# A change to a kernel

A Trainium2 kernel in raw Bass. Each change is traced through the code before it is run; then its result is given, and at the end why.

## The inputs

From the reference program:

~~~python
kernel_name = 'mk_xattn_ffn_d1_seqx_r4_61f9c6'
~~~

The reference program's inputs, by name, type and shape:

~~~text
x: float32 [4, 1024, 256]
ctx_1024: float32 [4, 77, 256]
L0_xattn_Wq: float32 [256, 256]
L0_xattn_bq: float32 [256]
L0_xattn_Wk: float32 [256, 256]
L0_xattn_bk: float32 [256]
L0_xattn_Wv: float32 [256, 256]
L0_xattn_bv: float32 [256]
L0_xattn_Wo: float32 [256, 256]
L0_xattn_bo: float32 [256]
L0_ffn_w_fc: float32 [1024, 256]
L0_ffn_b_fc: float32 [1024]
L0_ffn_w_proj: float32 [256, 1024]
L0_ffn_b_proj: float32 [256]
~~~

## The kernel

This version passes the check below. Parts that the changes do not touch are left out, as marked.

~~~python
from contextlib import ExitStack
import concourse.bass as bass
from concourse import mybir
ALU = mybir.AluOpType
ACT = mybir.ActivationFunctionType
AX = mybir.AxisListType
F32 = mybir.dt.float32
BF16 = mybir.dt.bfloat16
I32 = mybir.dt.int32
P = 128
T = 512
S = T // P
EPS = 1e-5
TINY = 2.0 ** -126
EXP_MASK = 0x7F800000
MAGIC = 1.5 * 2.0 ** (23 - 3)
MAGIC_BF = 1.5 * 2.0 ** (7 - 3)
class Tile:
    def __init__(self, i, off):
        self.i, self.off = i, off
        self.n = 2 * i + off
        self.u = off % 2
        self.pair = i + off // 2
    @property
    def next(self):
        return Tile(self.i, self.off + 1)
    @property
    def prev(self):
        return Tile(self.i, self.off - 1)
    def at(self, d):
        return Tile(self.i, self.off + d)
class Near:
    def __init__(self, t, last):
        n = t.off if isinstance(t.i, int) else 2
        self.b2, self.b1, self.a1, self.a2 = n >= 2, n >= 1, n < last, n < last - 1
tile = Tile
def wait(eng, sem, value):
    if isinstance(value, int) and value <= 0:
        return
    eng.wait_ge(sem, value)
def wait_apart(eng, sem, value, passed):
    wait(eng, sem, value)
    if not isinstance(value, int):
        eng.sem_inc(passed, 1)
def by_block(v, mag):
    vb = v.rearrange("p (b k) -> p b k", k=32)
    return vb, mag.unsqueeze(2).to_broadcast([P, vb.shape[1], 32])
def add_magic(v, mag):
    vb, mb = by_block(v, mag)
    return vb, vb, mb, ALU.add
def sub_magic(v, mag, dst):
    vb, mb = by_block(v, mag)
    return dst.rearrange("p (b k) -> p b k", k=32), vb, mb, ALU.subtract
def xattn_ffn(nc, x, ctx_in, Wq, bq, Wk, bk, Wv, bv, Wo, bo, w_fc, b_fc, w_proj, b_proj, out):
    B, SEQ, D = x.shape
    KEYS = ctx_in.shape[1]
    H, DH = 16, 16
    HID = w_fc.shape[0]
    KC = D // P
    G = 2
    PAIRS = H // 2
    MAIN = 64
    SLOT = 16
    KP = MAIN + SLOT
    REST = KEYS - MAIN
    MC = HID // P
    NT = B * SEQ // T
    NB = D // 32
    assert (D, H * DH, T * 2, KC, MC) == (256, D, SEQ, 2, 8) and 0 < REST <= SLOT
    x_t = x.rearrange("b s d -> (b s) d").rearrange("(t p s) d -> t p s d", p=P, s=S)
    out_t = out.rearrange("b s d -> (b s) d").rearrange("(t p s) d -> t p s d", p=P, s=S)
    ctx_rows = ctx_in.rearrange("b k d -> (b k) d")
    CR = B * KEYS
    CONSTS = 10
    es = ExitStack()
    with es:
        def sb(name, shape, dt=F32):
            return es.enter_context(nc.sbuf_tensor(name, shape, dt))
        def sem(name):
            return es.enter_context(nc.semaphore(name))
# ... lines 81 to 135 left out
        def early(cols):
            at[0] += cols
            return x1[:, at[0] - cols:at[0]]
# ... lines 139 to 151 left out
        xq = sb("xq", [P, S * D], BF16)
# ... lines 153 to 158 left out
        ps = es.enter_context(nc.psum_tensor("ps", [P, 8, 512], F32))
# ... lines 160 to 206 left out
        s_mx = sem("max_ready")
# ... lines 208 to 220 left out
        s_qt2 = sem("xq_step")
        s_xq = sem("xq_ready")
        s_xqT = sem("xq_transposed")
        s_xqTc = sem("xqT_copied")
        s_f1 = sem("ffn1_done")
# ... lines 226 to 238 left out
        V_BANK = (PVV, MI, MI + 1, MI)
        BY_POOL, BY_DVE = ((0, 1), (1, 2), (2, 3), (3, 4), (6, 7), (7, 8)), ((4, 5), (5, 6))
        LAST_F2 = 2
        LAST_BY_POOL, LAST_BY_DVE = ((0, 2), (6, 7)), ((2, 4), (4, 6), (7, 8))
        first = Tile(0, 0)
        def load_x(act, t):
            wait_apart(act, s_xn1, t.n - 1, s_past_act)
            wait_apart(act, s_xb, t.n - 1, s_past_act)
            act.dma_start(x_in[:, t.u, :, :], x_t[t.n, :, :, :]).then_inc(s_x[t.u], 16)
        def load_v(sp, b, g):
            for n, v in enumerate((v_main, v_rest)):
                sp.dma_start(v_st[:, g, n * P:(n + 1) * P], v[:, b, g * P:(g + 1) * P]).then_inc(s_vst[g], 16)
        def stack_q(sp, t):
            wait_apart(sp, s_sa, 10 * (t.n - 1), s_past_sp)
            for r, (q, ready) in enumerate(((q_hi, s_qhi), (q_lo, s_qlo), (q_hi, s_qhi))):
                if r < 2:
                    wait_apart(sp, ready, 2 * t.n + 2, s_past_sp)
                for jj in range(4):
                    sp.dma_start(stack[32 * r:32 * r + 32, t.u, jj:PAIRS:4, :],
                                 q[32 * jj:32 * jj + 32, :, :]).then_inc(s_qst[t.u], 16)
        def stack_max(sp, t):
            wait_apart(sp, s_mTc, t.n + 1, s_past_sp)
            sp.dma_start(stack[96:98, t.u, :, :], maxT[:, :]).then_inc(s_mst[t.u], 16)
        QDMA, MDMA = 12 * 16, 16
        def sp_step(sp, t):
            near = Near(t, NT - 1)
            if near.a1:
                stack_q(sp, t.at(1))
            if near.a1 and t.u == 1:
                wait_apart(sp, s_pv, 10 * t.n + 5, s_past_sp)
                load_v(sp, t.pair + 1, 0)
            if near.a1:
                stack_max(sp, t.at(1))
            if near.a1 and t.u == 1:
                wait_apart(sp, s_pv, 10 * t.n + 10, s_past_sp)
                load_v(sp, t.pair + 1, 1)
        def pe_ffn1(pe, t, lo, hi):
            for m in range(lo, hi):
                wait(pe, s_gelu, 8 * t.n + m - 3)
                for k in range(KC):
                    i = nc.tensor.matmul(ps[:, m % 4, :], wfT[:, k, m, :], xqT[:, k, bass.ds(t.n * T, T)],
                                         start=(k == 0), stop=(k == KC - 1))
                i.then_inc(s_f1, 1)
        def pe_amaxT(pe, t):
            wait(pe, s_am, t.n + 1)
            wait(pe, s_pt, 3 * t.n - 2)
            for s in range(S):
                i = nc.tensor.transpose(ps[:, 4, s * P:(s + 1) * P], amax[:, s * P:(s + 1) * P], ident[:, :])
            i.then_inc(s_at, 1)
        def pe_magic(pe, t):
            wait(pe, s_pa, t.n + 1)
            wait(pe, s_mb, t.n)
            for s in range(S):
                i = nc.tensor.matmul(ps[:, 5, s * P:(s + 1) * P],
                                     pow_all[:, s, :], magic_eye[:, :],
                                     start=True, stop=True)
            i.then_inc(s_mr, 1)
        def pe_ffn2(pe, t, s):
            is_last = isinstance(t.n, int) and t.n == NT - 1
            if s == 0:
                wait(pe, s_addp, len(BY_POOL) * t.n + len(LAST_BY_POOL if is_last else BY_POOL))
                wait(pe, s_addd, len(BY_DVE) * t.n + len(LAST_BY_DVE if is_last else BY_DVE))
                if is_last:
                    wait(pe, s_gelu, MC * NT)
                else:
                    wait(pe, s_y, t.n)
            tok = slice(s * P, (s + 1) * P)
            dst = ps[:, (LAST_F2 if is_last else 6) + s // 2, (s % 2) * D:(s % 2) * D + D]
            for m in range(MC):
                nc.tensor.matmul(dst, hq[:, t.u, m, tok], wpT[:, m, :], start=(m == 0), stop=False)
            i = nc.tensor.matmul(dst, mag_hid[:, t.u, tok], neg_wsum[:, :], start=False, stop=True)
            if s == S - 1 or (is_last and s == 1):
                i.then_inc(s_f2, 1)
        def pe_step2(pe, t):
            near = Near(t, NT - 1)
            for s in range(S):
                if near.a2:
                    pe_ffn1(pe, t.at(2), 2 * s, 2 * s + 2)
                if near.b1:
                    pe_ffn2(pe, t.at(-1), s)
                if near.b1 and not near.b2 and s == 1:
                    wait(pe, s_mb, 2)
                    pe_xqT(pe, Tile(0, NT - 1), 16 * NT)
                if near.a1 and s == S - 2:
                    pe_amaxT(pe, t.at(1))
            if near.b1 and not near.b2:
                wait(pe, s_xqTc, NT)
            if near.a1:
                pe_magic(pe, t.at(1))
        def phase2_tensor(pe):
            t, last = Tile(0, 0), Tile(0, NT - 1)
            pe.wait_ge(s_exp, 10 * NT)
            pe.wait_ge(s_wc, 2)
            pe_ffn1(pe, t, 0, 2)
            pe.wait_ge(s_att, 2 * NT)
            pe_ffn1(pe, t, 2, 4)
            pe.wait_ge(s_x1, NT - 1)
            for s in range(S):
                pe_wo(pe, last, s)
            pe_ffn1(pe, t, 4, MC)
            pe.wait_ge(s_xqTc, NT - 2)
            pe_xqT(pe, last.prev, 16 * NT)
            pe_ffn1(pe, t.next, 0, 4)
            pe_amaxT(pe, t)
            pe_ffn1(pe, t.next, 4, MC)
            pe.wait_ge(s_xqTc, NT - 1)
            pe_magic(pe, t)
            pe.wait_ge(s_x1, NT)
            pe.wait_ge(s_ws, 1)
            steps(pe, pe_step2)
            for s in range(S):
                pe_ffn2(pe, last, s)
        def act_gelu(act, t, lo, hi):
            for m in range(lo, hi):
                wait(act, s_f1, 8 * t.n + m + 1)
                for parts, done in ((BY_POOL, s_addp), (BY_DVE, s_addd)):
                    for n, (lo, hi) in enumerate(parts):
                        if lo == m:
                            wait(act, done, len(parts) * (t.n - 2) + n + 1)
                nc.scalar.activation(hid[:, t.u, m, :], ps[:, m % 4, :], ACT.Gelu, bias=b_hid[:, m:m + 1]).then_inc(s_gelu, 1)
        def act_pow(act, t):
            wait(act, s_pt, 3 * t.n + 3)
            wait(act, s_mr, t.n)
            nc.scalar.activation(pow_all[:, :, :].rearrange("p s (b q) -> p s b q", q=4),
                                 pow_tok[:, :].rearrange("p (s b) -> p s b", s=S).unsqueeze(3).to_broadcast([P, S, 32, 4]), ACT.Copy).then_inc(s_pa, 1)
        def act_mag(act, t):
            wait(act, s_mr, t.n + 1)
            wait(act, s_f2, t.n - 1)
            nc.scalar.activation(mag_hid[:, t.u, :], ps[:, 5, :], ACT.Copy).then_inc(s_mb, 1)
        def act_step2(act, t):
            near = Near(t, NT - 1)
            if near.a2:
                act_gelu(act, t.at(2), 0, 6)
            if near.b1 and not near.b2:
                act_xqT(act, Tile(0, NT - 1))
            if near.a1:
                act_pow(act, t.at(1))
            if near.a2:
                act_gelu(act, t.at(2), 6, 8)
            if near.a1:
                act_mag(act, t.at(1))
        def phase2_scalar(act):
            t, last = Tile(0, 0), Tile(0, NT - 1)
            for s in range(S):
                act_xn2(act, last.prev, s)
            act.wait_ge(s_pv, 10 * NT)
            act_gelu(act, t, 0, MC)
            act_xqT(act, last.prev)
            act_gelu(act, t.next, 0, MC)
            act_pow(act, t)
            act_mag(act, t)
            for s in range(S):
                act_xn2(act, last, s)
            steps(act, act_step2)
        def dve_amax(dve, t):
            wait(dve, s_gelu, 8 * t.n + MC)
            wait(dve, s_at, t.n)
            nc.vector.tensor_reduce(amax, hid[:, t.u, :, :].rearrange("p m n -> p n m"), AX.X, ALU.max,
                                    apply_absolute_value=True).then_inc(s_am, 1)
        def dve_pow(dve, t):
            wait(dve, s_at, t.n + 1)
            wait(dve, s_pa, t.n)
            nc.vector.tensor_reduce(pow_tok[:, :], ps[:, 4, :].rearrange("p (b q) -> p b q", q=4),
                                    AX.X, ALU.max).then_inc(s_pt, 1)
            wait(dve, s_pt, 3 * t.n + 1)
            nc.vector.tensor_scalar(pow_tok[:, :], pow_tok[:, :], TINY, None, ALU.max).then_inc(s_pt, 1)
            wait(dve, s_pt, 3 * t.n + 2)
            nc.vector.tensor_scalar(pow_tok[:, :].bitcast(I32), pow_tok[:, :].bitcast(I32), EXP_MASK, None,
                                    ALU.bitwise_and).then_inc(s_pt, 1)
        def quantise_hid(eng, engine, t, lo, hi, done):
            wait(eng, s_mb, t.n + 1)
            wait(eng, s_f2, t.n - 1)
            engine.tensor_tensor(hq[:, t.u, lo:hi, :], hid[:, t.u, lo:hi, :],
                                 mag_hid[:, t.u, :].unsqueeze(1).to_broadcast([P, hi - lo, T]), ALU.add).then_inc(done, 1)
        def dve_y(dve, t):
            wait(dve, s_f2, t.n + 1)
            wait(dve, s_x1b, t.n + 1)
            wait(dve, s_out[t.u], 16 * (t.pair + 1))
            nc.vector.tensor_tensor(y[:, t.u, :, :].rearrange("p s d -> p (s d)"),
                                    ps[:, 6:8, :].rearrange("p b n -> p (b n)"),
                                    x1[:, bass.ds(t.n * (S * D), S * D)], ALU.add).then_inc(s_y, 1)
        def dve_step2(dve, t):
            near = Near(t, NT - 1)
            if near.b2:
                dve_y(dve, t.at(-2))
            if near.a1:
                dve_amax(dve, t.at(1))
            else:
                x1_bp(nc.vector, t.at(-1))
            for lo, hi in BY_DVE if near.a1 else LAST_BY_DVE:
                quantise_hid(dve, nc.vector, t, lo, hi, s_addd)
            if near.a1:
                dve_pow(dve, t.at(1))
            if not near.b1:
                dve_amax2(dve, Tile(0, NT - 1))
        def phase2_vector(dve):
            last = Tile(0, NT - 1)
            dve.wait_ge(s_wc, 4)
            with nc.allow_low_precision(reason="the sums have at most 8 bits"):
                nc.vector.tensor_reduce(neg_wsum[:, :], wpT[:, :, :].rearrange("p m d -> p d m"), AX.X, ALU.add,
                                        negate=True).then_inc(s_ws, 1)
            dve_amax2(dve, last.prev)
            dve_x1(dve, last)
            dve_ln2_stats(dve, last)
            dve_amax(dve, Tile(0, 0))
            dve_pow(dve, Tile(0, 0))
            steps(dve, dve_step2)
            dve_y(dve, last.prev)
            x1_bp(nc.vector, last)
            for h in range(2):
                dve.wait_ge(s_f2, NT + h)
                dve.wait_ge(s_x1b, NT)
                dve.wait_ge(s_out[1], 16 * (NT // 2))
                nc.vector.tensor_tensor(y[:, 1, 2 * h:2 * h + 2, :].rearrange("p s d -> p (s d)"), ps[:, LAST_F2 + h, :],
                                        x1[:, ((NT - 1) * S + 2 * h) * D:((NT - 1) * S + 2 * h + 2) * D],
                                        ALU.add).then_inc(s_y, 1)
        def x1_bp(engine, t):
            engine.tensor_tensor(x1[:, bass.ds(t.n * (S * D), S * D)].rearrange("p (s d) -> p s d", d=D),
                                 x1[:, bass.ds(t.n * (S * D), S * D)].rearrange("p (s d) -> p s d", d=D),
                                 bp_all[:, :].unsqueeze(1).to_broadcast([P, S, D]), ALU.add).then_inc(s_x1b, 1)
        def pool_step2(pool, t):
            for lo, hi in BY_POOL if Near(t, NT - 1).a1 else LAST_BY_POOL:
                quantise_hid(pool, nc.gpsimd, t, lo, hi, s_addp)
            near = Near(t, NT - 1)
            if not near.b1:
                pool_xq(pool, Tile(0, NT - 1))
        def phase2_sync(sp):
            with sp.Fori(0, NT // 2 - 1) as i:
                for off in range(2):
                    t = tile(i, off)
                    wait_apart(sp, s_y, t.n + 1, s_past_sp)
                    sp.dma_start(out_t[t.n, :, :, :], y[:, t.u, :, :]).then_inc(s_out[t.u], 16)
            sp.wait_ge(s_y, NT - 1)
            sp.dma_start(out_t[NT - 2, :, :, :], y[:, 0, :, :]).then_inc(s_out[0], 16)
            for h in range(2):
                sp.wait_ge(s_y, NT + h)
                sp.dma_start(out_t[NT - 1, :, 2 * h:2 * h + 2, :], y[:, 1, 2 * h:2 * h + 2, :]).then_inc(s_out[1], 16)
            sp.wait_ge(s_out[0], 16 * (NT // 2 + 1))
            sp.wait_ge(s_out[1], 16 * (NT // 2 + 2))
        def steps(eng, step):
            step(eng, Tile(0, 0))
            step(eng, Tile(0, 1))
            with eng.Fori(0, NT // 2 - 2) as i:
                step(eng, Tile(i, 2))
                step(eng, Tile(i, 3))
            step(eng, Tile(0, NT - 2))
            step(eng, Tile(0, NT - 1))
        block = es.enter_context(nc.Block())
        @block.sync
        def _(sp):
            def load_w(n, w):
                sp.dma_start(w_nat[:, n, :, :], w.rearrange("(o p) d -> p o d", p=P)).then_inc(s_w[n], 16)
            sp.dma_start(ctx_nat[:, 0:2, :], ctx_rows[0:2 * P, :].rearrange("(c p) d -> p c d", p=P)).then_inc(s_ctx, 16)
            sp.dma_start(ctx_nat[0:CR - 2 * P, 2, :], ctx_rows[2 * P:CR, :]).then_inc(s_ctx, 16)
            sp.dma_start(x_in[:, 0, :, :], x_t[0, :, :, :]).then_inc(s_x[0], 16)
            load_w(0, Wk)
            load_w(2, Wq)
            for n, b in enumerate((bq, bk)):
                for g in range(G):
                    sp.dma_start(b_qk[:, n, g:g + 1], b[g * P:(g + 1) * P].rearrange("(p o) -> p o", o=1)).then_inc(s_bqk, 16)
            load_w(1, Wv)
            for k in range(KC):
                sp.dma_start(bv_nat[:, k:k + 1], bv[k * P:(k + 1) * P].rearrange("(p o) -> p o", o=1)).then_inc(s_bv, 16)
            sp.dma_start(x_in[:, 1, :, :], x_t[1, :, :, :]).then_inc(s_x[1], 16)
            load_w(3, Wo)
            sp.dma_start(bo_all[:, :], bo.partition_broadcast(P)).then_inc(s_bias, 16)
            sp.dma_start(wf_nat[:, :], w_fc.rearrange("(p m) d -> p (m d)", m=MC)).then_inc(s_wf, 16)
            sp.dma_start(wp_nat[:, :].rearrange("p (o n) -> p o n", o=2),
                         w_proj.rearrange("(o p) n -> p o n", p=P)).then_inc(s_wp, 16)
            sp.dma_start(bp_all[:, :], b_proj.partition_broadcast(P)).then_inc(s_bias, 16)
            sp.dma_start(b_hid[:, :], b_fc.rearrange("(p m) -> p m", m=MC)).then_inc(s_bias, 16)
            for u in range(2):
                sp.sem_inc(s_out[u], 16)
            stack_q(sp, first)
            stack_max(sp, first)
            steps(sp, sp_step)
            phase2_sync(sp)
        def rstd(pool, t, mv, dst, bias, step, done):
            wait(pool, step, 3 * t.n + 3)
            wait(pool, s_xn1 if mv is mv1 else s_xn2, t.n)
            nc.gpsimd.tensor_tensor(dst[:, :], mv[:, :, 1], neg_half[:, :], ALU.pow).then_inc(done, 1)
            wait(pool, done, 2 * t.n + 1)
            nc.gpsimd.tensor_tensor(bias[:, :], mv[:, :, 0], dst[:, :], ALU.mult).then_inc(done, 1)
        def add_bo(pool, t):
            wait(pool, s_x[t.u], 16 * (t.pair + 1))
            wait(pool, s_x1, t.n - 1)
            nc.gpsimd.tensor_tensor(x_bo[:, t.u, :, :], x_in[:, t.u, :, :],
                                    bo_all[:, :].unsqueeze(1).to_broadcast([P, S, D]), ALU.add).then_inc(s_xb, 1)
        def pool_xq(pool, t):
            wait(pool, s_qt2, 5 * t.n + 4)
            nc.gpsimd.tensor_tensor(*add_magic(xn2[:, :], mag2[:, :])).then_inc(s_qt2, 1)
            wait(pool, s_qt2, 5 * t.n + 5)
            nc.gpsimd.tensor_tensor(*sub_magic(xn2[:, :], mag2[:, :], xq[:, :])).then_inc(s_xq, 1)
        def quantise_weights(pool, n):
            w, dst = ((wf_nat, wf_q), (wp_nat, wp_q))[n]
            pool.wait_ge(s_tw, 4)
            pool.wait_ge(s_wqs, 5 * n + 4)
            nc.gpsimd.tensor_tensor(*add_magic(w, wf_mag[:, :])).then_inc(s_wqs, 1)
            pool.wait_ge(s_wqs, 5 * n + 5)
            nc.gpsimd.tensor_tensor(*sub_magic(w, wf_mag[:, :], dst)).then_inc(s_wq, 1)
        def pool_step(pool, t):
            near = Near(t, NT - 1)
            if near.a2:
                rstd(pool, t.at(2), mv1, rstd1, bias1, s_ln1, s_rs1)
            if near.b2:
                pool_xq(pool, t.at(-2))
                if near.a1:
                    x1_bp(nc.gpsimd, t.at(-2))
            if near.a1:
                add_bo(pool, t.at(1))
            if not near.b2:
                quantise_weights(pool, t.off)
            if near.b1:
                rstd(pool, t.at(-1), mv2, rstd2, bias2, s_ln2, s_rs2)
            if not near.a1:
                x1_bp(nc.gpsimd, t.at(-2))
        @block.gpsimd
        def _(pool):
            g = nc.gpsimd
            g.memset(ident[:, :], 0.0).then_inc(s_eye, 1)
            g.memset(ident_bf[:, :], 0.0).then_inc(s_eye, 1)
            g.memset(magic_eye[:, :], 0.0).then_inc(s_eye, 1)
            g.memset(neg_half[:, :], -0.5).then_inc(s_const, 1)
            for n, (m, v) in enumerate(((ident, 1.0), (ident_bf, 1.0), (magic_eye, MAGIC_BF))):
                pool.wait_ge(s_eye, 3 + n)
                g.affine_select(out=m[:, :], in_=m[:, :], compare_op=ALU.not_equal, fill=v, base=0,
                                pattern=[[-1, P]], channel_multiplier=1).then_inc(s_eye, 1)
            g.memset(head_mask[:, :], 1.0).then_inc(s_const, 1)
            g.memset(one_rest[:, :], 1.0).then_inc(s_const, 1)
            pool.wait_ge(s_const, 3)
            g.affine_select(out=head_mask[:, :], in_=head_mask[:, :], compare_op=ALU.is_ge, fill=0.0, base=0,
                            pattern=[[-DH, 8]], channel_multiplier=1).then_inc(s_const, 1)
            rest = one_rest[:, :].rearrange("p (j c) -> p j c", c=2 * DH)
            g.affine_select(out=rest, in_=rest, compare_op=ALU.is_ge, fill=0.0, base=0,
                            pattern=[[-2 * SLOT, 4], [0, 2 * DH]], channel_multiplier=1).then_inc(s_const, 1)
            pool.wait_ge(s_const, 5)
            g.affine_select(out=head_mask[:, :], in_=head_mask[:, :], compare_op=ALU.is_ge, fill=0.0, base=DH - 1,
                            pattern=[[DH, 8]], channel_multiplier=-1).then_inc(s_const, 1)
            g.affine_select(out=rest, in_=rest, compare_op=ALU.is_ge, fill=0.0, base=2 * REST - 1,
                            pattern=[[2 * SLOT, 4], [0, 2 * DH]], channel_multiplier=-1).then_inc(s_const, 1)
            g.memset(move[:, :, :], 0.0).then_inc(s_const, 1)
            g.memset(ctx_rest[:, :, :, :], 0.0).then_inc(s_const, 1)
            pool.wait_ge(s_const, 9)
            g.memset(k_all[:, :, :, 2 * KEYS:].rearrange("p b j k -> p (b j) k"), 0.0).then_inc(s_const, 1)
            pool.wait_ge(s_const, CONSTS)
            rstd(pool, first, mv1, rstd1, bias1, s_ln1, s_rs1)
            rstd(pool, first.next, mv1, rstd1, bias1, s_ln1, s_rs1)
            pool.wait_ge(s_bo, 1)
            add_bo(pool, first)
            steps(pool, pool_step)
            last = Tile(0, NT - 1)
            pool_xq(pool, last.prev)
            rstd(pool, last, mv2, rstd2, bias2, s_ln2, s_rs2)
            steps(pool, pool_step2)
        def pe_xT(pe, t):
            wait(pe, s_xn1, t.n + 1)
            wait(pe, s_qlo, 2 * t.n)
            wait(pe, s_x1, t.n - 2)
            for k in range(KC):
                for s in range(S):
                    i = nc.tensor.transpose(ps[:, MI + k, s * P:(s + 1) * P], xn1[:, s, k * P:(k + 1) * P], ident[:, :])
                i.then_inc(s_xT, 1)
        def pe_q(pe, t, g, k):
            wait(pe, s_xTc, 2 * t.n + 2)
            i = nc.tensor.matmul(ps[:, MI + g, :], wT[:, 2, k, g * P:(g + 1) * P], xnT[:, k, :],
                                 start=(k == 0), stop=(k == KC - 1))
            if k == KC - 1:
                i.then_inc(s_q, 1)
        def pe_q_but_last(pe, t):
            for g, k in ((0, 0), (0, 1), (1, 0)):
                pe_q(pe, t, g, k)
        def pe_max_scores(pe, t, n):
            s, g, f = n // 4, n // 2 % 2, n % 2
            if n == 0:
                wait(pe, s_qhi, 2 * t.n + 2)
                wait(pe, s_kblk, G * (t.n // 2 + 1) if isinstance(t.n, int) and t.n < 3 else G * B)
                wait(pe, s_mTc, t.n)
            wait(pe, s_mx, 16 * t.n + n - 1)
            if n == 1:
                wait(pe, s_xqTc, t.n - 3)
            nc.tensor.matmul(ps[:, SB0 + f, 0:4 * KEYS], q_hi[:, g, s * P:(s + 1) * P],
                             kblk[:, t.pair, g, 2 * f:2 * f + 2, 0:2 * KEYS], start=True, stop=True).then_inc(s_sb, 1)
        def pe_maxT(pe, t):
            wait(pe, s_mx, 16 * t.n + 16)
            for s in range(S):
                i = nc.tensor.transpose(ps_bf[0:H, SB0, s * P:(s + 1) * P], neg_max[:, s, :], ident_bf[:, :])
            i.then_inc(s_mT, 1)
        def pe_scores(pe, t, n):
            g, j = n // 5, n % 5
            if n == 0:
                wait(pe, s_kr, t.pair + 1)
                wait(pe, s_qst[t.u], QDMA * (t.pair + 1))
                wait(pe, s_mst[t.u], MDMA * (t.pair + 1))
            wait(pe, s_exp, 10 * t.n + n - 1)
            if j == 0:
                for jj in range(4):
                    i = nc.tensor.matmul(ps[32 * jj:32 * jj + 32, SA0 + n % 2, :], k_rest[:, 4 * g + jj, :],
                                         stack[0:98, t.u, 4 * g + jj, :], start=True, stop=True)
            else:
                i = nc.tensor.matmul(ps[:, SA0 + n % 2, :], k_all[0:98, t.pair, 4 * g + j - 1, 0:2 * MAIN],
                                     stack[0:98, t.u, 4 * g + j - 1, :], start=True, stop=True)
            i.then_inc(s_sa, 1)
        def pe_pv(pe, t, n, ones):
            g, j = n // 5, n % 5
            if j == 0:
                if not ones:
                    wait(pe, s_vst[g], 32 * t.pair)
                    wait(pe, s_att, 2 * t.n + g)
                    wait(pe, s_exp, 10 * t.n + n + 1)
                i = nc.tensor.matmul(ps[:, PVV + ones, :], one_rest[:, :] if ones else v_st[:, g, P:2 * P],
                                     prob[:, 0, :], start=True, stop=False)
            else:
                if not ones:
                    wait(pe, s_exp, 10 * t.n + n + 1)
                q = slice(32 * (j - 1), 32 * j)
                i = nc.tensor.matmul(ps[q, PVV + ones, :], one_main[:, :] if ones else v_st[:, g, q],
                                     prob[:, j, :], start=False, stop=True)
            if ones:
                i.then_inc(s_pv, 1)
        def pe_wo(pe, t, s, q_read=0):
            if s == 0:
                wait(pe, s_att, 2 * t.n + 2)
                wait(pe, s_qlo, q_read)
            for g in range(G):
                i = nc.tensor.matmul(ps[:, MI + s // 2, (s % 2) * D:(s % 2) * D + D],
                                     attnT[t.u][:, g, s * P:(s + 1) * P], wT[:, 3, g, :],
                                     start=(g == 0), stop=(g == G - 1))
            if s == S - 1:
                i.then_inc(s_wo, 1)
        def pe_xqT(pe, t, mx_read):
            wait(pe, s_xq, t.n + 1)
            wait(pe, s_mx, mx_read)
            for k in range(KC):
                for s in range(S):
                    i = nc.tensor.transpose(ps_bf[:, SB0 + 1, k * T + s * P:k * T + (s + 1) * P],
                                            xq[:, s * D + k * P:s * D + (k + 1) * P], ident_bf[:, :])
            i.then_inc(s_xqT, 1)
        def pe_ffn_weights(pe, n):
            pe.wait_ge(s_wq, n + 1)
            pe.wait_ge(s_mTc, NT)
            pe.wait_ge(s_xqTc, NT - 3)
            for f in range(2):
                if n:
                    pe.wait_ge(s_wc, 2)
                for m in range(8):
                    if n == 0:
                        src = wf_q.rearrange("p (m d) -> p m d", m=MC)[:, m, f * P:(f + 1) * P]
                    else:
                        src = wp_q.rearrange("p (o r m) -> p o m r", o=2, m=MC)[:, m % 2, 4 * f + m // 2, :]
                    i = nc.tensor.transpose(ps_bf[:, SB0 + f, m * P:(m + 1) * P], src, ident_bf[:, :])
                i.then_inc(s_wt, 1)
        def pe_step(pe, t):
            near = Near(t, NT - 1)
            def scores(*n):
                for m in n:
                    pe_scores(pe, t, m)
            def max_units(*units):
                if near.a1:
                    for unit in units:
                        pe_max_scores(pe, t.at(1), unit)
            def products(n, between=()):
                pe_pv(pe, t, n, 0)
                max_units(*between)
                pe_pv(pe, t, n, 1)
            scores(0, 1)
            if not near.b2:
                pe.wait_ge(s_sel, 1 + t.off)
            if near.a1:
# ... lines 707 to 755 left out
            if not near.a1:
                pe.wait_ge(s_wc, 4)
            if near.b2:
                pe_xqT(pe, t.at(-2), 16 * (t.n + 2) if near.a1 else 16 * NT)
            if near.a2:
                pe_q_but_last(pe, t.at(2))
        def pe_wT(pe, n, bank, read):
            pe.wait_ge(s_w[n], 16)
            wait(pe, s_cw, read)
            for k in range(KC):
                for o in range(2):
                    i = nc.tensor.transpose(ps[:, bank, (2 * k + o) * P:(2 * k + o + 1) * P],
                                            w_nat[:, n, o, k * P:(k + 1) * P], ident[:, :])
            i.then_inc(s_tw, 1)
        def pe_move_k(pe, j):
            g, jj = j // 4, j % 4
            wait(pe, s_kall, 2 * (j - 1))
            nc.tensor.matmul(ps[0:96, j % 2, 0:CR], move[:, jj, 0:96], kT_hi[:, g, :], start=True, stop=False)
            nc.tensor.matmul(ps[0:96, j % 2, 0:CR], move[:, jj, 64:160], kT_lo[:, g, :], start=False, stop=True).then_inc(s_k3, 1)
        def pe_v(pe, b, parts=(0, 1)):
            wait(pe, s_cv, 4 * (b + 1))
            wait(pe, s_vn, 2 * (b - 1))
            for n in parts:
                c = (ctx_main, ctx_rest)[n]
                dst = ps[:, V_BANK[b], n * D:(n + 1) * D]
                for k in range(KC):
                    i = nc.tensor.matmul(dst, c[:, k, b, :], wT[:, 1, k, :], start=(k == 0), stop=(k == KC - 1))
            if n == 1:
                i.then_inc(s_v, 1)
        @block.tensor
        def _(pe):
            pe.wait_ge(s_eye, 6)
            pe.wait_ge(s_ctx, 32)
            for k in range(KC):
                for c in range(3):
                    r = min(P, CR - c * P)
                    i = nc.tensor.transpose(ps[:, 4 + k, c * P:c * P + r], ctx_nat[0:r, c, k * P:(k + 1) * P], ident[0:r, 0:r])
                i.then_inc(s_tc, 1)
            pe_wT(pe, 0, 0, 0)
            pe_wT(pe, 2, 1, 0)
            pe.wait_ge(s_cc, 2)
            pe.wait_ge(s_cw, 1)
            for g in range(G):
                for k in range(KC):
                    i = nc.tensor.matmul(ps[:, 2 + g, 0:CR], wT[:, 0, k, g * P:(g + 1) * P], ctxT[:, k, :],
                                         start=(k == 0), stop=(k == KC - 1))
                i.then_inc(s_k, 1)
                if g == 0:
                    pe_xT(pe, first)
            pe.wait_ge(s_cw, 2)
            pe_wT(pe, 1, 0, 1)
            pe_wT(pe, 3, 1, 2)
            pe_q_but_last(pe, first)
            pe.wait_ge(s_mv, 2)
            pe.wait_ge(s_cw, 4)
            pe.wait_ge(s_klo, G)
            pe_move_k(pe, 0)
            pe_q(pe, first, 1, 1)
            pe_move_k(pe, 1)
            pe.wait_ge(s_bva, 1)
            for k in range(KC):
                i = nc.tensor.matmul(ps[:, PVV + 1, 0:D], bv_all[:, k, :], wT[:, 3, k, :], start=(k == 0), stop=(k == KC - 1))
            i.then_inc(s_bvo, 1)
            for n in range(16):
                pe_max_scores(pe, first, n)
                if n < 6:
                    pe_move_k(pe, n + 2)
                if n in (6, 9):
                    pe_v(pe, 0, (n // 9,))
                if n == 11:
                    pe_xT(pe, first.next)
            pe_maxT(pe, first)
            pe_q_but_last(pe, first.next)
            pe.wait_ge(s_vn, 2)
            pe.wait_ge(s_kall, 2 * PAIRS)
            pe.wait_ge(s_sel, 1)
            steps(pe, pe_step)
            phase2_tensor(pe)
        def act_xT(act, t, k):
            wait(act, s_q, 2 * t.n)
            wait(act, s_xT, 2 * t.n + k + 1)
            nc.scalar.activation(xnT[:, k, :], ps[:, MI + k, :], ACT.Copy).then_inc(s_xTc, 1)
        def act_qhi(act, t, g):
            wait(act, s_q, 2 * t.n + g + 1)
            if g == 0:
                wait(act, s_sb, 16 * t.n)
                prev_stacked(act, t)
            nc.scalar.activation(q_hi[:, g, :], ps[:, MI + g, :], ACT.Identity,
                                 bias=b_qk[:, 0, g:g + 1]).then_inc(s_qhi, 1)
        def prev_stacked(eng, t):
            if isinstance(t.n, int) and t.n == 0:
                return
            u = 1 - t.u
            wait(eng, s_qst[u], QDMA * (t.pair + t.u))
        def act_maxT(act, t):
            wait(act, s_mT, t.n + 1)
            if not (isinstance(t.n, int) and t.n == 0):
                wait(act, s_mst[1 - t.u], MDMA * (t.pair + t.u))
            nc.scalar.activation(maxT[:, :], ps_bf[0:H, SB0, 0:T], ACT.Copy).then_inc(s_mTc, 1)
        def act_exp(act, t, n):
            wait(act, s_sa, 10 * t.n + n + 1)
            wait(act, s_pv, 10 * t.n + n - 4)
            nc.scalar.activation(prob[:, n % 5, :], ps[:, SA0 + n % 2, :], ACT.Exp, scale=DH ** -0.5).then_inc(s_exp, 1)
        def act_rsum(act, t, g):
            wait(act, s_pv, 10 * t.n + 5 * (g + 1))
            wait(act, s_rsum, 2 * t.n + g)
            nc.scalar.activation(ln_sum[:, :], ps[:, PVV + 1, :], ACT.Ln).then_inc(s_ln, 1)
            wait(act, s_ln, 2 * t.n + g + 1)
            wait(act, s_att, 2 * t.n + g - 1)
            nc.scalar.activation(rsum[:, g, :], ln_sum[:, :], ACT.Exp, scale=-1.0).then_inc(s_rsum, 1)
        def act_xqT(act, t):
            wait(act, s_xqT, t.n + 1)
            nc.scalar.activation(xqT[:, :, bass.ds(t.n * T, T)], ps_bf[:, SB0 + 1, :].rearrange("p (k n) -> p k n", k=KC),
                                 ACT.Copy).then_inc(s_xqTc, 1)
        def act_xn1(act, t, s):
            if s == 0:
                wait(act, s_rs1, 2 * t.n + 2)
                wait(act, s_xT, 2 * t.n)
            i = nc.scalar.activation(xn1[:, s, :], x_in[:, t.u, s, :], ACT.Identity, bias=bias1[:, s:s + 1],
                                     scale=rstd1[:, s:s + 1])
            if s == S - 1:
                i.then_inc(s_xn1, 1)
        def act_xn2(act, t, s):
            if s == 0:
                wait_apart(act, s_rs2, 2 * t.n + 2, s_past_act)
                wait_apart(act, s_xq, t.n, s_past_act)
            i = nc.scalar.activation(xn2[:, s * D:(s + 1) * D], x1[:, bass.ds(t.n * (S * D) + s * D, D)], ACT.Identity,
                                     bias=bias2[:, s:s + 1], scale=rstd2[:, s:s + 1])
            if s == S - 1:
                i.then_inc(s_xn2, 1)
        def act_k_rest(act, b):
            nc.scalar.activation(k_rest[:, :, :], k_all[:, b, :, 2 * MAIN:], ACT.Copy).then_inc(s_kr, 1)
        def act_max_rows(b):
            nc.scalar.activation(k_all[96:98, b:b + 2, :, 0:2 * KEYS].rearrange("p b j (k i) -> p (b j) k i", i=2),
                                 ident[96:98, 96:98].unsqueeze(1).unsqueeze(1).to_broadcast([2, 2 * PAIRS, KEYS, 2]),
                                 ACT.Copy).then_inc(s_sel, 1)
        def act_ctx(b):
            for k in range(KC):
                rows = ctxT[:, k, b * KEYS:(b + 1) * KEYS]
                nc.scalar.activation(ctx_main[:, k, b, :].rearrange("p (n i) -> p n i", i=2),
                                     rows[:, 0:MAIN].unsqueeze(2).to_broadcast([P, MAIN, 2]), ACT.Copy).then_inc(s_cv, 1)
                dst = ctx_rest[:, k, b, :].rearrange("p (j n i) -> p j n i", j=4, i=2)
                nc.scalar.activation(dst[:, :, 0:REST, :],
                                     rows[:, MAIN:].unsqueeze(1).unsqueeze(3).to_broadcast([P, 4, REST, 2]),
                                     ACT.Copy).then_inc(s_cv, 1)
        def act_ffn_weights(act, n):
            for f in range(2):
                act.wait_ge(s_wt, 2 * n + f + 1)
                dst = wpT[:, 4 * f:4 * (f + 1), :] if n else wfT[:, f, :, :]
                nc.scalar.activation(dst.rearrange("p a b -> p (a b)"), ps_bf[:, SB0 + f, :], ACT.Copy).then_inc(s_wc, 1)
        def act_step(act, t):
            near = Near(t, NT - 1)
            act_exp(act, t, 0)
            act_exp(act, t, 1)
            if near.a2:
                load_x(act, t.at(2))
            if near.a1:
                act_qhi(act, t.at(1), 0)
                act_qhi(act, t.at(1), 1)
            if near.b2:
                act_xn2(act, t.at(-2), 0)
            if not near.a1:
                act_ffn_weights(act, 0)
            for n in range(2, 10):
                act_exp(act, t, n)
                if not near.b1 and 2 <= n < 5:
                    act_ctx(n - 1)
                if not near.b1 and n == 7:
                    act_max_rows(2)
                if not near.a1 and n == 7:
                    act_ffn_weights(act, 1)
                if near.b2 and 2 <= n < 5:
                    act_xn2(act, t.at(-2), n - 1)
                if n == 5:
                    act_rsum(act, t, 0)
                    if near.a1 and t.u == 1:
                        act_k_rest(act, t.pair + 1)
                    if near.a2:
                        for s in range(S):
                            act_xn1(act, t.at(2), s)
                if near.a2 and n == 8:
                    for k in range(KC):
                        act_xT(act, t.at(2), k)
            if near.a1:
                act_maxT(act, t.at(1))
            act_rsum(act, t, 1)
            if near.b2:
                act_xqT(act, t.at(-2))
        @block.scalar
        def _(act):
            act.preload_act_table_set("natural_log_exp_and_others")
            act.wait_ge(s_eye, 4)
            act_max_rows(0)
            for k in range(KC):
                act.wait_ge(s_tc, k + 1)
                nc.scalar.activation(ctxT[:, k, :], ps[:, 4 + k, 0:CR], ACT.Copy).then_inc(s_cc, 1)
            def act_wT(n, made):
                act.wait_ge(s_tw, made)
                nc.scalar.activation(wT[:, n, :, :].rearrange("p k d -> p (k d)"), ps[:, (made - 1) % 2, :],
                                     ACT.Copy).then_inc(s_cw, 1)
            act_wT(0, 1)
            act_wT(2, 2)
            for s in range(S):
                act_xn1(act, first, s)
            act.wait_ge(s_bqk, 16 * 2 * G)
            def act_khi(g):
                act.wait_ge(s_k, g + 1)
                nc.scalar.activation(kT_hi[:, g, :], ps[:, 2 + g, 0:CR], ACT.Identity, bias=b_qk[:, 1, g:g + 1]).then_inc(s_khi, 1)
            act_khi(0)
            for k in range(KC):
                act_xT(act, first, k)
            act_khi(1)
            act_wT(1, 3)
            act_wT(3, 4)
            act.wait_ge(s_const, CONSTS)
            act.wait_ge(s_cc, 2)
            act_ctx(0)
            act_qhi(act, first, 0)
            act.wait_ge(s_one, 2)
            for j in range(PAIRS):
                if j == 1:
                    act_qhi(act, first, 1)
                if j == 6:
                    for s in range(S):
                        act_xn1(act, first.next, s)
                act.wait_ge(s_k3, j + 1)
                for i in range(2):
                    nc.scalar.activation(k_all[0:96, :, j, i:2 * KEYS:2],
                                         ps[0:96, j % 2, 0:CR].rearrange("p (b k) -> p b k", b=B),
                                         ACT.Copy, scale=pair_head[0:96, i:i + 1]).then_inc(s_kall, 1)
            for k in range(KC):
                act_xT(act, first.next, k)
            act_maxT(act, first)
            wait(act, s_kall, 2 * PAIRS)
            wait(act, s_sel, 1)
            act_k_rest(act, 0)
            steps(act, act_step)
            phase2_scalar(act)
        def dve_stats(dve, t, src, st, mv, step):
            wait_apart(dve, s_rs1 if mv is mv1 else s_rs2, 2 * t.n, s_past_dve)
            for s in range(S):
                i = nc.vector.bn_stats(st[:, s, :], src(s))
            i.then_inc(step, 1)
            wait_apart(dve, step, 3 * t.n + 1, s_past_dve)
            for s in range(S):
                i = nc.vector.bn_aggr(mv[:, s, :], st[:, s, :])
            i.then_inc(step, 1)
            wait(dve, step, 3 * t.n + 2)
            nc.vector.tensor_scalar(mv[:, :, 0], mv[:, :, 0], -1.0, None, ALU.mult)
            nc.vector.tensor_scalar(mv[:, :, 1], mv[:, :, 1], EPS, None, ALU.add).then_inc(step, 1)
        def dve_ln1_stats(dve, t):
            wait(dve, s_x[t.u], 16 * (t.pair + 1))
            dve_stats(dve, t, lambda s: x_in[:, t.u, s, :], stats1, mv1, s_ln1)
        def dve_x1(dve, t):
            wait(dve, s_wo, t.n + 1)
            wait(dve, s_xb, t.n + 1)
            nc.vector.tensor_tensor(x1[:, bass.ds(t.n * (S * D), S * D)],
                                    ps[:, MI:MI + 2, :].rearrange("p b n -> p (b n)"),
                                    x_bo[:, t.u, :, :].rearrange("p s d -> p (s d)"), ALU.add).then_inc(s_x1, 1)
        def dve_ln2_stats(dve, t):
            wait_apart(dve, s_x1, t.n + 1, s_past_dve)
            dve_stats(dve, t, lambda s: x1[:, bass.ds(t.n * (S * D) + s * D, D)], stats2, mv2, s_ln2)
        def dve_amax2(dve, t):
            wait(dve, s_xn2, t.n + 1)
            wait(dve, s_xq, t.n)
            magic(dve, xn2[:, :], mag2[:, :], s_qt2, 5 * t.n)
        def magic(dve, v, mag, step, base):
            nc.vector.tensor_reduce(mag, v.rearrange("p (b k) -> p b k", k=32), AX.X, ALU.max,
                                    apply_absolute_value=True).then_inc(step, 1)
            wait(dve, step, base + 1)
            nc.vector.tensor_scalar(mag, mag, TINY, None, ALU.max).then_inc(step, 1)
            wait(dve, step, base + 2)
            nc.vector.tensor_scalar(mag.bitcast(I32), mag.bitcast(I32), EXP_MASK, None, ALU.bitwise_and).then_inc(step, 1)
            wait(dve, step, base + 3)
            nc.vector.tensor_scalar(mag, mag, MAGIC, None, ALU.mult).then_inc(step, 1)
        def dve_qlo(dve, t):
            for g in range(G):
                wait(dve, s_qhi, 2 * t.n + g + 1)
                if g == 0:
                    prev_stacked(dve, t)
                nc.vector.scalar_tensor_tensor(q_lo[:, g, :], ps[:, MI + g, :], b_qk[:, 0, g:g + 1], q_hi[:, g, :],
                                               ALU.add, ALU.subtract).then_inc(s_qlo, 1)
        def dve_max(dve, t, n):
            s, g, f = n // 4, n // 2 % 2, n % 2
            wait(dve, s_sb, 16 * t.n + n + 1)
            if n == 0:
                wait(dve, s_mT, t.n)
            h = 8 * g + 4 * f
            nc.vector.tensor_reduce(neg_max[:, s, :].rearrange("p (i j) -> p j i", i=2)[:, h // 2:h // 2 + 2, :],
                                    ps[:, SB0 + f, 0:4 * KEYS].rearrange("p (j k i) -> p j i k", j=2, i=2),
                                    AX.X, ALU.max, negate=True).then_inc(s_mx, 1)
        def dve_attn(dve, t, g):
            wait(dve, s_rsum, 2 * t.n + g + 1)
            wait(dve, s_wo, t.n - 1)
            nc.vector.tensor_tensor(attnT[t.u][:, g, :], ps[:, PVV, :], rsum[:, g, :], ALU.mult).then_inc(s_att, 1)
        def block_k(b):
            for g in range(G):
                mask = head_mask[:, :].rearrange("p (j i) -> p j i", i=2).unsqueeze(3).to_broadcast([P, 4, 2, KEYS])
                src = kT_hi[:, g, b * KEYS:(b + 1) * KEYS].unsqueeze(1).unsqueeze(1).to_broadcast([P, 4, 2, KEYS])
                dst = kblk[:, b, g, :, :].rearrange("p j (k i) -> p j i k", i=2)
                nc.vector.tensor_tensor(dst, src, mask, ALU.mult).then_inc(s_kblk, 1)
        def diagonal_v(dve, b):
            dve.wait_ge(s_v, b + 1)
            for n, ones in enumerate((one_main, one_rest)):
                w = ones.shape[1]
                dst = v_st[:, :, n * P:(n + 1) * P] if b == 0 else (v_main, v_rest)[n][:, b, :].rearrange("p (g c) -> p g c", g=G)
                nc.vector.tensor_tensor(dst.rearrange("p g (r c) -> p g r c", c=w),
                                        ps[:, V_BANK[b], n * D:(n + 1) * D].rearrange("p (g r c) -> p g r c", g=G, c=w),
                                        ones[:, :].unsqueeze(1).unsqueeze(1).to_broadcast([P, G, P // w, w]),
                                        ALU.mult).then_inc(s_vn, 1)
        def dve_step(dve, t):
# ... lines 1067 to 1076 left out
            if near.a1:
                for m in range(4, 6):
                    dve_max(dve, t.at(1), m)
            if near.b2 and near.a1:
                dve_amax2(dve, t.at(-2))
            if not near.b1:
# ... lines 1083 to 1088 left out
            if near.a1:
                dve_max(dve, t.at(1), 7)
            if not near.b2:
                block_k(t.off + 1)
            if near.b1:
# ... lines 1094 to 1100 left out
            if not near.b1:
                weights_magic(dve, 1)
            elif not near.b2:
                block_k(3)
        def weights_magic(dve, n):
            dve.wait_ge((s_wf, s_wp)[n], 16)
            wait(dve, s_wq, n)
            magic(dve, (wf_nat, wp_nat)[n], wf_mag[:, :], s_wqs, 5 * n)
        @block.vector
        def _(dve):
            dve_ln1_stats(dve, first)
            dve.wait_ge(s_const, CONSTS)
            nc.vector.tensor_reduce(parity[:, :], ident[:, :].rearrange("p (c i) -> p i c", i=2), AX.X, ALU.max).then_inc(s_one, 1)
            nc.vector.tensor_reduce(pair_head[:, :], head_mask[:, :].rearrange("p (j i) -> p i j", i=2), AX.X, ALU.max).then_inc(s_one, 1)
            dve.wait_ge(s_one, 2)
            nc.vector.tensor_copy(one_main[:, :].rearrange("p (i d) -> p i d", i=2),
                                  parity[:, :].unsqueeze(2).to_broadcast([P, 2, DH])).then_inc(s_one, 1)
            rest = one_rest[:, :].rearrange("p (j i d) -> p j i d", i=2, d=DH)
            nc.vector.tensor_tensor(rest, rest, parity[:, :].unsqueeze(1).unsqueeze(3).to_broadcast([P, 4, 2, DH]),
                                    ALU.mult).then_inc(s_one, 1)
            eyes = ident_bf[:, :].rearrange("p (j c) -> p j c", j=4)
            nc.vector.tensor_copy(move[:, :, 0:64].rearrange("p j (r c) -> p j r c", r=2),
                                  eyes.unsqueeze(2).to_broadcast([P, 4, 2, 32])).then_inc(s_mv, 1)
            nc.vector.tensor_copy(move[:, :, 128:160], eyes).then_inc(s_mv, 1)
            dve.wait_ge(s_bv, 16 * KC)
            nc.vector.tensor_copy(bv_all[:, :, :], bv_nat[:, :].unsqueeze(2).to_broadcast([P, KC, P])).then_inc(s_bva, 1)
            dve.wait_ge(s_bqk, 16 * 2 * G)
            for g in range(G):
                dve.wait_ge(s_khi, g + 1)
                nc.vector.scalar_tensor_tensor(kT_lo[:, g, :], ps[:, 2 + g, 0:CR], b_qk[:, 1, g:g + 1], kT_hi[:, g, :],
                                               ALU.add, ALU.subtract).then_inc(s_klo, 1)
            block_k(0)
            dve_ln1_stats(dve, first.next)
            dve_qlo(dve, first)
            for n in range(16):
                dve_max(dve, first, n)
                if n == 3:
                    dve.wait_ge(s_bias, 16 * 3)
                    dve.wait_ge(s_bvo, 1)
                    nc.vector.tensor_tensor(bo_all[:, :], bo_all[:, :], ps[:, PVV + 1, 0:D], ALU.add).then_inc(s_bo, 1)
                if n == 11:
                    dve.wait_ge(s_one, 4)
                    diagonal_v(dve, 0)
            weights_magic(dve, 0)
            steps(dve, dve_step)
            phase2_vector(dve)
_INS = ["x", "ctx_1024", "L0_xattn_Wq", "L0_xattn_bq", "L0_xattn_Wk", "L0_xattn_bk", "L0_xattn_Wv", "L0_xattn_bv",
        "L0_xattn_Wo", "L0_xattn_bo", "L0_ffn_w_fc", "L0_ffn_b_fc", "L0_ffn_w_proj", "L0_ffn_b_proj"]
def kernel(**inputs):
# ... lines 1150 to 1155 left out
    for name in _INS:
        a = _np.ascontiguousarray(inputs[name])
        arrays[f"in_{name}_dram"] = a
        args.append(nc.dram_tensor(f"in_{name}_dram", a.shape, _mybir.dt.from_np(a.dtype), kind="ExternalInput").ap())
    args.append(nc.dram_tensor("out_dram", (4, 1024, 256), _mybir.dt.float32, kind="ExternalOutput").ap())
# ... lines 1161 to 1164 left out
~~~

## The check

Each version is built for the chip and then run in the instruction-level simulator with its race detector on. The run must end, and the outputs must be finite and agree with the reference within bounds. A version can fail by a data race, a semaphore race, a deadlock, NaN or inf, wrong values, a read of memory that it has not written, or a refusal by the build. The simulator fills memory that was never written with NaN and refuses most reads of bytes that still belong to an earlier tile.

## Change 1, to the kernel above

~~~diff
--- before.py
+++ after.py
@@ -383,6 +383,7 @@
                 act_xn2(act, last.prev, s)
             act.wait_ge(s_pv, 10 * NT)
             act_gelu(act, t, 0, MC)
+            act_xqT(act, last.prev.prev)
             act_xqT(act, last.prev)
             act_gelu(act, t.next, 0, MC)
             act_pow(act, t)
@@ -939,7 +940,7 @@
             if near.a1:
                 act_maxT(act, t.at(1))
             act_rsum(act, t, 1)
-            if near.b2:
+            if near.b2 and near.a1:
                 act_xqT(act, t.at(-2))
         @block.scalar
         def _(act):
~~~

### Trace

1. The diff, hunk by hunk.
   - Hunk 1 adds `act_xqT(act, last.prev.prev)` to `phase2_scalar`, after `act_gelu(act, t, 0, MC)`. It touches s_xqT, s_xqTc, bank SB0+1 and xqT.
   - Hunk 2 changes `if near.b2:` to `if near.b2 and near.a1:` at the end of `act_step`. It drops one `act_xqT` call and its wait on s_xqT.

2. Tile numbers. NT = 4·1024/512 = 8. In `act_step`, tiles 2 to 6 still copy tiles 0 to 4. Tile 7 has `near.a1` false, so its copy of tile 5 disappears. `last.prev.prev` is Tile(0, 5), so the copy of tile 5 is the one moved. The total of s_xqTc stays 8 and its order stays 5, 6, 7.

3. Can the later copy deadlock with PE? The scalar queue now does the eight gelus of tile 0 first, waiting for s_f1 1 to 8. PE issues `pe_ffn1(pe, t, 0, 2)`, `(2, 4)` and `(4, MC)` before `pe.wait_ge(s_xqTc, NT - 2)`, and those matmuls read xqT of tile 0 only. For m=7 they need s_gelu 4. PE's wait for s_exp 80 is met by step 7, s_wc 2 by `act_ffn_weights`, and s_att 16 by `act_rsum`. `pe_wo` of tile 7 needs s_x1 7, which does not need xqT of tile 5. All f1 units complete, the gelus run, then `wait(act, s_xqT, t.n + 1)` = 6 is met by `pe_xqT` at the end of `pe_step(7)`. s_xqTc reaches 6 and PE goes on. `pe_ffn_weights` waits only for NT-3 = 5, given by the step of tile 6. No cycle is visible here; the middle of `pe_step` is left out.

4. Is bank SB0+1 overwritten before the late copy? The next `pe_xqT`, of tile 6, stands after `pe.wait_ge(s_xqTc, NT - 2)` = 6. The constants of the banks are left out. `pe_ffn1` uses banks 0 to 3 under waits for s_exp and s_att, which suggests SA0 and PVV there. `pe_magic` on bank 5 stands after a wait for s_xqTc 7. The PSUM side closes by these waits.

5. Does xqT of tile 5 arrive before its use? `pe_ffn1` of tile 5 comes in `pe_step2`, after PE has passed s_xqTc 7. That closes the data read.

6. What went with the removed wait? The old copy held the scalar queue until s_xqT was 6, meaning PE had finished reading `xq` for tile 5. Only then did `act_xn2(act, last.prev, s)` run. Is `xq`, which is a single buffer, still protected against `pool_xq` of tile 6?

7. The write: `nc.gpsimd.tensor_tensor(*sub_magic(xn2[:, :], mag2[:, :], xq[:, :]))`. Its waits are s_qt2 34 and 35. These come from `dve_amax2` of tile 6, which waits for s_xn2 7 and s_xq 6, and from the pool's own add. s_xn2 7 comes from `act_xn2` of tile 6, which waits for s_rs2 14 and s_xq 6. None of these names s_xqT or s_xqTc. In the old order the scalar queue's wait for s_xqT 6 preceded it; now that wait is after `act_xn2` and eight gelus.

8. Could another path order PE's read? The reading transposes are at the end of `pe_step(7)`, after `pe.wait_ge(s_wc, 4)`.
   - DVE's `dve.wait_ge(s_wc, 4)` concerns an event before those transposes.
   - The scalar queue's last `act_rsum` waits for s_pv 80. Scores and products are in the partly omitted `pe_step`, but the call that follows them in print is `pe_xqT`; s_pv is incremented by `pe_pv`, not by the transposes.
   - s_rs2 14 goes back to s_ln2 21, s_x1 7 and s_wo 7, and `phase2_tensor` issues only the eighth `pe_wo`, so the seventh lies within the steps, in the left-out part before `pe_xqT`.
   - s_xq 6 is the data that PE reads, so it precedes the read.
   - The first signal of PE after the transposes is s_xqT itself, then s_f1 of phase 2. `act_xn2` of tile 6 waits for neither.
   
   `dve_step` is partly left out; the printed lines wait for s_xqT only in `act_xqT`.

9. Neighbouring tiles. For tile 5, the step of tile 6 copies tile 4 before step 7 does `act_xn2` of tile 5, so that pair stays ordered. For tile 7, `act_xqT(act, last.prev)` still stands before `act_xn2(act, last, s)`. Only the pair of tile 5's read and tile 6's write loses its order. The Trainium skill's overview states that engines run in parallel and synchronise only through semaphores, so PE's read and GpSimd's write of `xq` are free of each other.

10. Weighing. No hang, bank overwrite or semaphore ambiguity was found. The chain scalar, vector, pool is long, so values would probably be right in time, but nothing orders the write of `xq` after the transposes. The forecast is a race on `xq` in SBUF, reported by the detector.

Verdict before the run: it fails with a data race (chance of passing: 8 in 100).

### Result

The version failed with a data race.

~~~text
RaceCondition: Single-core race (core 0)
WRITE(xq) without proper synchronization with prior op READ(xq) which is PE instruction #733, but this WRITE is only synchronized with PE instructions through #732.
Prior Instruction I-1823 :  PE Matmult wait:S[max_ready]>=128 out=[dt.bfloat16@ps_set+5120:[[8192, 128], [1, 128]]] in=[dt.bfloat16@ident_bf_set:[[128, 128], [1, 128]], dt.bfloat16@xq_set:[[1024, 128], [1, 128]]] start_tensor_calc=True stop_tensor_calc=True is_transpose=True tile_size=(128, 128) tile_position=(0, 0) 
Current Instruction I-498 :  PL TensorTensor wait:S[xq_step]>=35 out=[dt.bfloat16@xq_set:[[1024, 128], [1, 1024]]] in=[dt.float32@xn2_set:[[1024, 128], [1, 1024]], dt.float32@mag2_set:[[32, 128], [1, 32], [0, 32]]] op=AluOpType.subtract  update:S[xq_ready]++1
~~~

## Trying a fix

Steps 6 to 9 found this fault. PE instruction #733, I-1823, is tile 5's transpose reading `xq`; I-498 is GpSimd's tile 6 `sub_magic`, waiting for `xq_step` 35. GpSimd needs its own wait for s_xqT 6 before that write, leaving the late copy where it is.

~~~diff
--- before.py
+++ after.py
@@ -589,4 +589,5 @@
             steps(pool, pool_step)
             last = Tile(0, NT - 1)
+            pool.wait_ge(s_xqT, NT - 2)
             pool_xq(pool, last.prev)
             rstd(pool, last, mv2, rstd2, bias2, s_ln2, s_rs2)
~~~

s_xqT reaches 6 on the last transpose of tile 5, so the write follows every read. Its seventh increment needs s_xq 7, which GpSimd gives only after the new wait, so the count is unambiguous. The transposes of tile 5 need nothing that GpSimd does later, since the original order already made this write wait for them. The remaining risk is another order in left-out lines that the moved wait supplied. Chance of passing: 90 in 100.

The patched version passed the check.

The pass bears out that the missing order was the one fault that the check reports; the patched version was not run on a chip. The patch cures it and keeps the late copy. It also holds back the add on `xn2`, which does not touch `xq`; a wait inside `pool_xq` before `sub_magic` would spare that. Another place is the scalar queue, before `act_xn2(act, last.prev, s)`. Neither of these two placements was run.

## Why change 1 failed

The deciding rule is in the overview page of the Trainium skill: engines synchronise only through semaphores, and unsynchronised access to one memory is a hazard. Before the change, the scalar queue's `wait(act, s_xqT, t.n + 1)` for tile 5 stood ahead of `act_xn2(act, last.prev, s)`, and s_xn2 7 carried that order through `dve_amax2` to GpSimd. On a chip. GpSimd could overwrite `xq` while PE still transposes tile 5; not run, and how often is unknown.

The trace in hindsight. The forecast was right, and by the true cause. Steps 6 to 8 decided it: the removed wait for s_xqT 6, the waits 34 and 35 in `pool_xq`, and no other printed path from the transposes to GpSimd. Step 3 is wrong that `act_rsum` gives s_att 16: `dve_attn` raises s_att, after its wait for the s_rsum that `act_rsum` raises. That does not change the forecast. Step 4 inferred the placement of SA0 and PVV from waits, a guess; the message gives offset 5120 in bf16, 5120/1024 = bank 5, for SB0+1. Step 8 left `dve_step` and part of `pe_step` open. The message settles that doubt, since the write is ordered only through `#732` and the read is `#733`. The patched version passed with the late copy in place, which agrees with steps 3 to 5. Step 10's remark that values would probably be right is a guess, not run.

To carry over. When a call that contains a wait is moved later on its queue, list what the instructions it used to precede release on other engines. For each buffer that is written again, check that the next writer still waits, itself or through other engines, for a semaphore raised after the last read. Check in the same way each read or write that must follow another engine's write.
